# Token-to-partition layout changed from chunk-major to interleaved across all stages, with wider contiguous DMA rows

A Trainium2 kernel in raw Bass, reviewed for correctness before it was run.

## The reference

~~~python
import numpy as np
import jax
import jax.numpy as jnp
def _softmax(x, axis=-1):
    return jax.nn.softmax(x, axis=axis)
def _gelu(x):
    return jax.nn.gelu(x, approximate=True)
def _silu(x):
    return jax.nn.silu(x)
def _sigmoid(x):
    return jax.nn.sigmoid(x)
def _layernorm(x, axis=-1, eps=1e-05):
    m = jnp.mean(x, axis=axis, keepdims=True)
    v = jnp.var(x, axis=axis, keepdims=True)
    return (x - m) / jnp.sqrt(v + eps)
def _scatter_add(tgt, idx, src, axis=0):
    return tgt.at[idx].add(src)
def _segment_sum(src, seg, n):
    return jax.ops.segment_sum(src, seg, n)
kernel_name = 'mk_prb_d1_jaxref_r8_7efaf9'
def setup_inputs(seed: int=0):
    np.random.seed(seed)
    _w = jnp.asarray
    def _L0_attn_setup():
        import jax, jax.numpy as jnp
        import numpy as np
        import math
        N_HEADS = 16
        FACTOR = 5
        key = jax.random.key(seed)
        ks = jax.random.split(key, 9)
        B, T, D = (2, 256, 128)
        s = D ** (-0.5)
        return {'x': jax.random.normal(ks[0], (B, T, D), dtype=jnp.float32), 'Wq': jax.random.normal(ks[1], (D, D), dtype=jnp.float32) * s, 'bq': jnp.zeros((D,), dtype=jnp.float32), 'Wk': jax.random.normal(ks[2], (D, D), dtype=jnp.float32) * s, 'bk': jnp.zeros((D,), dtype=jnp.float32), 'Wv': jax.random.normal(ks[3], (D, D), dtype=jnp.float32) * s, 'bv': jnp.zeros((D,), dtype=jnp.float32), 'Wo': jax.random.normal(ks[4], (D, D), dtype=jnp.float32) * s, 'bo': jnp.zeros((D,), dtype=jnp.float32)}
    _L0_attn_in = _L0_attn_setup()
    def _L0_ffn_setup():
        import jax, jax.numpy as jnp
        import numpy as np
        import math
        MAX_NORM = 0.95
        CURVATURE = 1.0
        TOP_K = 2
        EPS = 1e-07
        def _project_to_ball(x):
            norm = jnp.clip(jnp.linalg.norm(x, axis=-1, keepdims=True), EPS, None)
            scale = jnp.where(norm > MAX_NORM, MAX_NORM / norm, jnp.ones_like(norm))
            return x * scale
        key = jax.random.key(seed)
        ks = jax.random.split(key, 8)
        B, N, D, E, F = (2, 256, 128, 8, 512)
        x = jax.random.normal(ks[0], (B, N, D), dtype=jnp.float32)
        c = jax.random.normal(ks[1], (E, D), dtype=jnp.float32)
        centroids = c / jnp.linalg.norm(c, axis=-1, keepdims=True) * 0.5
        Wp = jax.random.normal(ks[2], (D, D), dtype=jnp.float32) * 0.02
        bp = jnp.zeros((D,), dtype=jnp.float32)
        W1 = jax.random.normal(ks[3], (E, D, F), dtype=jnp.float32) * 0.02
        b1 = jnp.zeros((E, F), dtype=jnp.float32)
        W2 = jax.random.normal(ks[4], (E, F, D), dtype=jnp.float32) * 0.02
        b2 = jnp.zeros((E, D), dtype=jnp.float32)
        return {'x': x, 'centroids': centroids, 'Wp': Wp, 'bp': bp, 'W1': W1, 'b1': b1, 'W2': W2, 'b2': b2}
    _L0_ffn_in = _L0_ffn_setup()
    _d = {'L0_attn_x': _L0_attn_in['x'], 'L0_attn_Wq': _L0_attn_in['Wq'], 'L0_attn_bq': _L0_attn_in['bq'], 'L0_attn_Wk': _L0_attn_in['Wk'], 'L0_attn_bk': _L0_attn_in['bk'], 'L0_attn_Wv': _L0_attn_in['Wv'], 'L0_attn_bv': _L0_attn_in['bv'], 'L0_attn_Wo': _L0_attn_in['Wo'], 'L0_attn_bo': _L0_attn_in['bo'], 'L0_ffn_centroids': _L0_ffn_in['centroids'], 'L0_ffn_Wp': _L0_ffn_in['Wp'], 'L0_ffn_bp': _L0_ffn_in['bp'], 'L0_ffn_W1': _L0_ffn_in['W1'], 'L0_ffn_b1': _L0_ffn_in['b1'], 'L0_ffn_W2': _L0_ffn_in['W2'], 'L0_ffn_b2': _L0_ffn_in['b2']}
    _x0 = _d['L0_attn_x']
    _d['L0_attn_x'] = jax.random.normal(jax.random.fold_in(jax.random.key(seed), 1), (32, 256, 128), dtype=_x0.dtype)
    del _x0
    return _d
def reference(L0_attn_x, L0_attn_Wq, L0_attn_bq, L0_attn_Wk, L0_attn_bk, L0_attn_Wv, L0_attn_bv, L0_attn_Wo, L0_attn_bo, L0_ffn_centroids, L0_ffn_Wp, L0_ffn_bp, L0_ffn_W1, L0_ffn_b1, L0_ffn_W2, L0_ffn_b2):
    def _L0_attn_ref(x, Wq, bq, Wk, bk, Wv, bv, Wo, bo):
        import jax, jax.numpy as jnp
        import numpy as np
        import math
        N_HEADS = 16
        FACTOR = 5
        B, T, D = x.shape
        H = N_HEADS
        Hd = D // H
        scale = Hd ** (-0.5)
        def proj(W, b):
            return (x @ W + b).reshape(B, T, H, Hd).transpose(0, 2, 1, 3)
        q = proj(Wq, bq)
        k = proj(Wk, bk)
        v = proj(Wv, bv)
        q_norm = jnp.sum(jnp.abs(q), axis=-1)
        u = min(int(FACTOR * math.log(T)), T)
        _, index = jax.lax.top_k(q_norm, u)
        scores = jnp.einsum('bhqd,bhkd->bhqk', q, k) * scale
        causal = jnp.tril(jnp.ones((T, T), dtype=bool))
        scores = jnp.where(causal, scores, -jnp.inf)
        sel_scores = jnp.take_along_axis(scores, index[..., None], axis=2)
        sel_attn = jax.nn.softmax(sel_scores, axis=-1)
        sel_out = jnp.einsum('bhut,bhtd->bhud', sel_attn, v)
        attn_output = jnp.zeros_like(q)
        bI = jnp.arange(B)[:, None, None]
        hI = jnp.arange(H)[None, :, None]
        attn_output = attn_output.at[bI, hI, index].set(sel_out)
        out = attn_output.transpose(0, 2, 1, 3).reshape(B, T, D)
        return out @ Wo + bo
    def _L0_ffn_ref(x, centroids, Wp, bp, W1, b1, W2, b2):
        import jax, jax.numpy as jnp
        import numpy as np
        import math
        MAX_NORM = 0.95
        CURVATURE = 1.0
        TOP_K = 2
        EPS = 1e-07
        def _project_to_ball(x):
            norm = jnp.clip(jnp.linalg.norm(x, axis=-1, keepdims=True), EPS, None)
            scale = jnp.where(norm > MAX_NORM, MAX_NORM / norm, jnp.ones_like(norm))
            return x * scale
        B, N, D = x.shape
        E = centroids.shape[0]
        x_hyper = _project_to_ball(x @ Wp + bp)
        c_proj = _project_to_ball(centroids)
        x_norm_sq = jnp.sum(x_hyper * x_hyper, axis=-1)
        c_norm_sq = jnp.sum(c_proj * c_proj, axis=-1)
        x_norm_sq = jnp.clip(x_norm_sq, None, 0.99)
        c_norm_sq = jnp.clip(c_norm_sq, None, 0.99)
        dot = jnp.einsum('bnd,ed->bne', x_hyper, c_proj)
        diff_sq = jnp.maximum(x_norm_sq[..., None] + c_norm_sq - 2.0 * dot, 0.0)
        denom = (1.0 - x_norm_sq)[..., None] * (1.0 - c_norm_sq) + EPS
        arg = jnp.clip(1.0 + 2.0 * diff_sq / denom, 1.0 + EPS, None)
        dist = jnp.arccosh(arg)
        routing_logits = -dist / math.sqrt(CURVATURE)
        top_v, top_i = jax.lax.top_k(routing_logits, TOP_K)
        top_w = jax.nn.softmax(top_v, axis=-1)
        comb = jnp.sum(jax.nn.one_hot(top_i, E, dtype=x.dtype) * top_w[..., None], axis=2)
        h = jax.nn.gelu(jnp.einsum('bnd,edf->bnef', x, W1) + b1, approximate=False)
        y = jnp.einsum('bnef,efd->bned', h, W2) + b2
        out = jnp.einsum('bne,bned->bnd', comb, y)
        return out
    x = L0_attn_x
    xn = _layernorm(x, axis=-1)
    x = x + _L0_attn_ref(xn, L0_attn_Wq, L0_attn_bq, L0_attn_Wk, L0_attn_bk, L0_attn_Wv, L0_attn_bv, L0_attn_Wo, L0_attn_bo) + _L0_ffn_ref(xn, L0_ffn_centroids, L0_ffn_Wp, L0_ffn_bp, L0_ffn_W1, L0_ffn_b1, L0_ffn_W2, L0_ffn_b2)
    return x
_drawn_inputs = setup_inputs
def setup_inputs(seed=0):
    import zlib
    import numpy as np
    out = dict(_drawn_inputs(seed))
    spreads = {'L0_attn_bq': (0.0, 0.1),
     'L0_attn_bk': (0.0, 0.8),
     'L0_attn_bv': (0.0, 0.1),
     'L0_attn_bo': (0.0, 0.1),
     'L0_ffn_bp': (0.0, 0.1),
     'L0_ffn_b1': (0.0, 0.451),
     'L0_ffn_b2': (0.0, 0.1)}
    factors = {}
    for name, (base, spread) in spreads.items():
        noise = np.random.default_rng([zlib.crc32(name.encode()), seed]).standard_normal(out[name].shape)
        drawn = base * np.exp(spread * noise) if base else spread * noise
        out[name] = jnp.asarray(drawn.astype(out[name].dtype))
    for name, factor in factors.items():
        out[name] = (out[name] * factor).astype(out[name].dtype)
    return out
~~~

## The kernel before

This version passed the check below.

Parts that the change does not touch are left out, as marked.

~~~python
import concourse.bass as bass
from concourse import mybir
from contextlib import ExitStack
import math
F32 = mybir.dt.float32
F32R = mybir.dt.float32r
BF16 = mybir.dt.bfloat16
I32 = mybir.dt.int32
U32 = mybir.dt.uint32
ALU = mybir.AluOpType
ACT = mybir.ActivationFunctionType
AX = mybir.AxisListType
P = 128
B, T, D = 32, 256, 128
H, HD = 16, 8
TOP_Q = min(int(5 * math.log(T)), T)
E, F = 8, 512
LN_EPS, EPS, MAX_NORM, MAX_SQ = 1e-5, 1e-7, 0.95, 0.99
TC = T // P
NT = B * TC
NTOK = B * T
HG = 4
NG = H // HG
SL = HG * TOP_Q
NS = H * TOP_Q
GB = P // H
QB = B // GB
FC = F // P
TILE = 256
PT_TILES = 2 * NTOK // TILE + E
LIST = PT_TILES * TILE
XW = D + 1
NOWHERE = 1 << 20
SCALE = HD ** -0.5
BC = 8
WM = 4 * F + BC
WSLOTS = 4
SLOT_TILES = PT_TILES // WSLOTS
INIT = 9
BIG = 1e30
G0 = 2 * D
X0 = G0 + E
NP = X0 + D
KEEP = X0
BO0 = NP
NBR = NP + D
# ... lines 47 to 55 left out
class Nth:
# ... lines 57 to 70 left out
    def upto(self, lag=0, each=1, part=None, ring=1):
        off = self.off - lag
        within = each if part is None else part + 1
        return self.it * (self.size // ring * each) + (off // ring * each + within)
    def carry(self, eng, carried):
        if not self.known:
            eng.sem_inc(carried, 1)
class Space:
    def __init__(self, nc, stack, stage):
        self.nc, self.stack, self.stage = nc, stack, stage
    def sb(self, name, shape, dt=F32):
        return self.stack.enter_context(self.nc.sbuf_tensor(f"{self.stage}_{name}", shape, dt))
    def ps(self, name, shape, dt=F32):
        return self.stack.enter_context(self.nc.psum_tensor(f"{self.stage}_{name}", shape, dt))
    def sem(self, name):
        return self.stack.enter_context(self.nc.semaphore(f"{self.stage}_{name}"))
def ds(start, size):
    return bass.ds(start, size)
def prepare(nc, k, early, a):
    with ExitStack() as stack:
# ... lines 91 to 128 left out
        def _(sp):
            for dst, src in loads:
                sp.dma_start(dst, src).then_inc(loaded, 16)
            for j in range(2):
                early.load(sp, Nth(0, j, 2, B // 2))
            sp.wait_ge(loaded, 16 * len(loads))
            sp.wait_ge(parts_ready, 1)
            for j in range(3):
# ... lines 137 to 139 left out
        def _(g):
            chain = Chain(g, chain_g)
            g.memset(k.expert_bias[:, :, FC + 1:BC], 0.0)
            g.memset(mhalf[:, :], -0.5)
            g.memset(k.pow_mhalf[:, :], -0.5)
            g.memset(k.pow_half[:, :], 0.5)
            g.memset(ones_f[:, :], 1.0)
            g.memset(k.ident[:, :], 0.0)
            g.memset(head_mask[:, :, :, :], 1.0)
            g.memset(k.minus_rest[:, :], -1.0)
            g.memset(k.later[:, :], -BIG)
            g.memset(k.ones_bf[:, :], 1.0)
            g.iota(ramp_i[:, :], pattern=[[1, T]], base=0, channel_multiplier=0)
            g.iota(k.expert_id[:, :], pattern=[[1, E]], base=0, channel_multiplier=0,
                   allow_small_or_imprecise_dtypes=True)
            g.iota(k.tile_start[:, :], pattern=[[TILE, PT_TILES]], base=0, channel_multiplier=0,
                   allow_small_or_imprecise_dtypes=True)
            g.iota(k.token_id[:, :, :], pattern=[[P, NT], [NTOK, 2]], base=0, channel_multiplier=1)
            g.iota(k.token_in_batch[:, :], pattern=[[P, TC]], base=0, channel_multiplier=1,
                   allow_small_or_imprecise_dtypes=True)
            g.memset(k.unused[:, :, 0:D], 0.0)
            chain(g.iota(k.unused[:, :, D].bitcast(I32), pattern=[[0, INIT]], base=NOWHERE, channel_multiplier=0))
            g.tensor_copy(k.token_row[:, :], ramp_i[:, :])
            g.affine_select(out=k.later[:, :], in_=k.later[:, :], compare_op=ALU.is_ge, fill=0.0,
                            base=-1, pattern=[[1, T]], channel_multiplier=-1)
            g.affine_select(out=k.ident[:, :], in_=k.ident[:, :], compare_op=ALU.not_equal, fill=1.0,
                            base=0, pattern=[[-1, P]], channel_multiplier=1)
            g.affine_select(out=k.minus_rest[:, :], in_=k.minus_rest[:, :], compare_op=ALU.is_ge, fill=0.0,
                            base=0, pattern=[[-1, P]], channel_multiplier=1)
            chain(g.affine_select(out=head_mask[:, :, :, :], in_=head_mask[:, :, :, :], compare_op=ALU.is_ge, fill=0.0,
                                  base=0, pattern=[[-HD * HG, NG], [-HD, HG], [0, TOP_Q]], channel_multiplier=1))
            chain(g.affine_select(out=head_mask[:, :, :, :], in_=head_mask[:, :, :, :], compare_op=ALU.is_ge, fill=0.0,
                                  base=HD - 1, pattern=[[HD * HG, NG], [HD, HG], [0, TOP_Q]], channel_multiplier=-1))
            g.tensor_tensor(pair_mask[:, :, :], head_mask[:, 0:2, :, :].rearrange("p g j r -> p g (j r)"),
# ... lines 174 to 177 left out
        def _(v):
            chain = Chain(v, chain_v)
            v.wait_ge(loaded, 16 * len(loads))
            chain(v.tensor_tensor(cent_sq[:, :], cent[:, :], cent[:, :], ALU.mult))
            chain(v.tensor_reduce(cn[:, 0:1], cent_sq[:, :], AX.X, ALU.add))
# ... lines 183 to 206 left out
        def _(pe):
            pe.wait_ge(consts, 1)
            pe.wait_ge(loaded, 16 * len(loads))
            pe.wait_ge(cproj_ready, 1)
            pe.transpose(ps_wt[:, :], k.w_proj[:, X0:NP], k.ident[:, :])
            pe.transpose(ps_b[:, :], bias_rows[:, :], k.ident[0:NB1 + 2, 0:NB1 + 2])
            pe.transpose(ps_ct[:, :], cent_sq[:, :], k.ident[0:E, 0:E]).then_inc(tposed, 1)
            pe.wait_ge(t_copied, 1)
            pe.matmul(ps_m[:, 0, :], wp_t[:, :], c_t[:, :], start=True, stop=True)
            pe.matmul(ps_m[:, 1, :], ones_f[:, :], c_tsq[:, :], start=True, stop=True)
            pe.matmul(ps_m[0:1, 2, :], k.b_cols[:, 1:2], c_t[:, :], start=True, stop=True).then_inc(products, 1)
class Early:
    def __init__(self, nc, s, a):
        self.x_in = s.sb("x_in", [P, 2, 2, TC, D])
        self.x_loaded = [s.sem(f"x_loaded{i}") for i in range(2)]
        self.x_d = a["x"].rearrange("(w b) (c p) d -> p w (b c) d", p=P, b=2)
    def load(self, eng, pair):
        i = pair.mod(2)
        eng.dma_start(self.x_in[:, i, :, :, :].rearrange("p b c d -> p (b c) d"),
                      self.x_d[:, ds(pair.n, 1), :, :].rearrange("p w c d -> p (w c) d")).then_inc(self.x_loaded[i], 16)
def project(nc, k, early, a):
    XR = 4
    with ExitStack() as stack:
        s = Space(nc, stack, "project")
        xn = s.sb("xn", [P, XR, TC, D])
        xn_t = s.sb("xn_t", [P, 2, T])
        stats = s.sb("stats", [P, 2, TC, 6])
        mv = s.sb("mv", [P, XR, TC, 2])
        var = s.sb("var", [P, 2, TC])
# ... lines 236 to 240 left out
        ps_pr = [s.ps(f"ps_pr{i}", [P, TC, 512]) for i in range(2)]
        ps_k = [s.ps(f"ps_k{i}", [P, T]) for i in range(2)]
        xn_stored, w_loaded, w_stored = ([s.sem(f"{n}{i}") for i in range(2)] for n in ("xn_stored", "w_loaded", "w_stored"))
        (bias_stored, w_hi_made, w_made, stats_made, aggregated, var_ready, rstd_ready, xn_made, x_tposed, xt_copied,
         projected, kept) = (s.sem(n) for n in (
            "bias_stored", "w_hi_made", "w_made", "stats_made", "aggregated", "var_ready", "rstd_ready", "xn_made",
            "x_tposed", "xt_copied", "projected", "kept"))
        block = stack.enter_context(nc.Block())
        x_in, x_loaded = early.x_in, early.x_loaded
        xn_d = k.xn_dram[:, :].rearrange("(w c p) d -> p w c d", p=P, c=2 * TC)
        w1_d = a["W1"].rearrange("e d (u c f) -> d e u c f", u=2, c=2)
        w2_d = a["W2"].rearrange("e (u c f) d -> f e u c d", u=2, c=2)
        ws_d = k.w_dram[:, 0:4 * F].rearrange("(e p) (q u f) -> p e q u f", p=P, q=4, u=2)
        assert B // 2 == E * 2 and FC == 4
        turns = B // XR
        first, last_batch = Nth(0, 0, XR, B), Nth(turns - 1, XR - 1, XR, B)
        def pair_of(b):
            return Nth(b.it, b.off // 2, 2, B // 2)
        def batches(eng, step):
            for off in range(XR):
                step(Nth(0, off, XR, B))
# ... lines 262 to 267 left out
        def _(sp):
# ... lines 269 to 277 left out
                i = w.mod(2)
                sp.wait_ge(w_made, w.upto())
                sp.dma_start(ws_d[:, ds(w.it + w.off // 2, 1), :, w.mod(2), :].rearrange("p e q f -> p (e q) f"),
                             w_split[:, i, :, :, :].rearrange("p n a m -> p (n a) m").bitcast(F32)).then_inc(w_stored[i], 16)
            sp.dma_start(k.w_dram[:, 4 * F:WM].rearrange("(e p) m -> p e m", p=P), k.expert_bias[:, :, :]).then_inc(bias_stored, 16)
            load_w(pair_of(first))
            def step(w):
                i = w.mod(2)
                sp.wait_ge(xn_made, w.upto(each=2))
                sp.dma_start(xn_d[:, ds(w.n, 1), :, :].rearrange("p w c d -> p (w c) d"),
                             xn[:, 2 * i:2 * i + 2, :, :].rearrange("p b c d -> p (b c) d")).then_inc(xn_stored[i], 16)
                if w.plus(2).exists:
                    early.load(sp, w.plus(2))
                if w.after(1):
                    store_w(w.plus(-1))
                if w.plus(1).exists:
                    load_w(w.plus(1))
            for off in range(2):
                step(Nth(0, off, 2, B // 2))
            with sp.Fori(1, turns - 1) as it:
# ... lines 298 to 303 left out
            for i in range(2):
                sp.wait_ge(xn_stored[i], 16 * (B // 4))
                sp.wait_ge(w_stored[i], 16 * (B // 4))
        @block.gpsimd
        def _(g):
# ... lines 309 to 317 left out
            def step(b):
                if b.plus(3).exists:
                    root(b.plus(3))
                if b.mod(2) == 0:
# ... lines 322 to 325 left out
                    if w.after(2):
                        g.wait_ge(w_stored[i], w.upto(lag=2, each=16, ring=2))
                    g.tensor_tensor(w_split[:, i, :, 1, :], w_raw[:, i, :, :], w_split[:, i, :, 0, :].bitcast(F32), ALU.subtract
                                    ).then_inc(w_made, 1)
            batches(g, step)
        @block.vector
        def _(v):
            def moments(b):
                i, x = b.mod(2), b.mod(XR)
                v.wait_ge(x_loaded[x // 2], pair_of(b).upto(each=16, ring=2))
                for c in range(TC):
                    last = v.bn_stats(stats[:, i, c, :], x_in[:, x // 2, x % 2, c, :])
# ... lines 338 to 345 left out
            def norm(b):
                i, x = b.mod(2), b.mod(XR)
                if b.after(XR):
                    v.wait_ge(xn_stored[x // 2], pair_of(b).upto(lag=2, each=16, ring=2))
                    v.wait_ge(x_tposed, b.upto(lag=XR))
                v.wait_ge(rstd_ready, b.upto())
# ... lines 352 to 397 left out
        def _(act):
# ... lines 399 to 405 left out
            def step(b):
# ... lines 407 to 409 left out
                if i == 0:
                    w = pair_of(b)
                    act.wait_ge(w_loaded[w.mod(2)], w.upto(each=32, ring=2))
                    if w.after(2):
                        act.wait_ge(w_stored[w.mod(2)], w.upto(lag=2, each=16, ring=2))
                    act.activation(w_split[:, w.mod(2), :, 0, :], w_raw[:, w.mod(2), :, :], ACT.Copy).then_inc(w_hi_made, 1)
                act.wait_ge(projected, b.upto())
                act.activation(k.qvg[:, ds(b.n * TC, TC), :], ps_pr[i][:, :, 0:KEEP], ACT.Copy)
# ... lines 418 to 423 left out
def route(nc, k):
    with ExitStack() as stack:
# ... lines 426 to 460 left out
        def _(sp):
            for t in range(shares):
                sp.dma_start(rows_d[:, t, :], k.unused[:, :, :].rearrange("p n c -> p (n c)")).then_inc(rows_inited, 16)
            sp.wait_ge(idx_made, 1)
            sp.dma_start(k.idx_dram[:, :].rearrange("(g p) r -> p g r", p=P), idx_f[:, :, :]).then_inc(idx_stored, 16)
# ... lines 466 to 470 left out
        def _(pe):
# ... lines 472 to 476 left out
            pe.wait_ge(both_ready, 1)
            pair_mask = both[:, :, :].rearrange("p n e -> p (n e)")
            pe.matmul(ps_rank[:, :], k.minus_rest[:, :], pair_mask, start=True, stop=True)
            pe.matmul(ps_cnt[:, :], k.ones_bf[:, :], pair_mask, start=True, stop=True).then_inc(ranked, 1)
            pe.wait_ge(idx_loaded, 16)
            pe.transpose(ps_idx[0:SL, :], idx_rows[:, :], k.ident[:, :]).then_inc(idx_tposed, 1)
        @block.scalar
        def _(act):
            act.wait_ge(qn_tposed, 1)
            act.activation(qn_t[:, :, :], ps_qn[:, :, :], ACT.Copy).then_inc(qn_copied, 1)
        @block.gpsimd
        def _(g):
            g.wait_ge(n2_ready, 1)
            g.tensor_tensor(xs[:, :], n2[:, :], k.pow_mhalf[:, 0:NT], ALU.pow).then_inc(xs_ready, 1)
        @block.vector
        def _(v):
            chain = Chain(v, chain_v)
            dots = k.qvg[:, :, G0:X0]
            def over_experts(ap):
# ... lines 496 to 498 left out
            v.tensor_scalar(n2[:, :], k.norm_sq[:, :], EPS * EPS, None, ALU.max).then_inc(n2_ready, 1)
            v.wait_ge(qn_copied, 1)
            for r in range(0, TOP_Q, 8):
                for g in range(QB):
# ... lines 503 to 563 left out
def attend(nc, k, a):
    with ExitStack() as stack:
# ... lines 566 to 593 left out
            "idx_loaded", "x_loaded", "rows_loaded", "rows_sent"))
        (pick_made, q_gathered, q_masked, scored, maxed, exped, p_tposed,
         p_copied, valued, o_masked, o_turned, sel_made, placed, at_copied, out_made, based, back_made,
         inverted, ids_staged, tile_links, apart_made, back_too) = (s.sem(n) for n in (
            "pick_made", "q_gathered", "q_masked", "scored", "maxed",
            "exped", "p_tposed", "p_copied", "valued", "o_masked", "o_turned", "sel_made", "placed", "at_copied",
            "out_made", "based", "back_made", "inverted", "ids_staged", "tile_links", "apart_made",
            "back_too"))
        block = stack.enter_context(nc.Block())
        x_d = a["x"].rearrange("b (c p) d -> p b c d", p=P)
        xn_d = k.xn_dram[:, :].rearrange("(b c p) d -> p b c d", p=P, c=TC)
        idx_d = k.idx_dram[:, :].rearrange("(b h) r -> b (h r)", h=H)
        first, last_batch = Nth(0, 0, B, B), Nth(0, B - 1, B, B)
        def batches(step):
            for off in range(B):
                step(Nth(0, off, B, B))
        def v_of(b, c, g):
            n = b.n * TC + c
            return k.qvg[:, n:n + 1, D + 32 * g:D + 32 * (g + 1)].rearrange("p o d -> p (o d)")
        def hot_of(b, c, g):
            halves = pick[:, b.mod(2), c, g * SL:(g + 1) * SL].bitcast(BF16)
            return halves.rearrange("p (s w) -> p s w", w=2)[:, :, 1]
        @block.sync
        def _(sp):
            def load_x(b):
                i = b.mod(2)
                if b.after(2):
                    sp.wait_ge(based, b.upto(lag=2))
                sp.dma_start(x_in[:, i, :, :], x_d[:, ds(b.n, 1), :, :].rearrange("p b c d -> p (b c) d")
                             ).then_inc(x_loaded[i], 16)
            def load_idx(b):
                i = b.mod(2)
                if b.after(2):
                    sp.wait_ge(pick_made, b.upto(lag=2))
                sp.dma_start(idx_row[:, i, :], idx_d[ds(b.n, 1), :].to_broadcast([P, NS])).then_inc(idx_loaded[i], 16)
            def load_rows(b):
                i = b.mod(2)
                if b.after(2):
                    sp.wait_ge(rows_sent[i], b.upto(lag=2, each=64, ring=2))
                for j in range(2):
                    sp.dma_start(row_out[:, i, :, j, 0:D], xn_d[:, ds(b.n, 1), :, :].rearrange("p b c d -> p (b c) d")
                                 ).then_inc(rows_loaded[i], 16)
            load_idx(first)
            load_idx(first.plus(1))
# ... lines 638 to 648 left out
        def _(g):
            def scatter(b):
                i = b.mod(2)
                if b.after(2):
                    g.wait_ge(rows_sent[i], b.upto(lag=2, each=64, ring=2))
                g.tensor_copy(place_b[:, i, :, :], k.place[:, ds(b.n * 2, 2), :]).then_inc(ids_staged, 1)
                g.tensor_copy(row_out[:, i, :, :, D].bitcast(U32), k.token_id[:, ds(b.n * 2, 2), :]).then_inc(ids_staged, 1)
                g.wait_ge(rows_loaded[i], b.upto(each=32, ring=2))
                g.wait_ge(ids_staged, b.upto(each=2))
                for c in range(TC):
# ... lines 659 to 666 left out
        def _(v):
            def select(b, c):
                i = b.mod(2)
                if c == 0:
                    v.wait_ge(idx_loaded[i], b.upto(each=16, ring=2))
                    if b.after(2):
                        v.wait_ge(q_gathered, b.upto(lag=2))
# ... lines 674 to 683 left out
            def maxes(b):
# ... lines 685 to 688 left out
                for half in range(2):
                    v.tensor_reduce(minus_max[:, i, 2 * half:2 * half + 2], ps_s[:, 2 * half:2 * half + 2, :], AX.X, ALU.max,
                                    negate=True).then_inc(maxed, 1)
            def mask_o(b):
                i = b.mod(2)
# ... lines 694 to 751 left out
        def _(act):
# ... lines 753 to 762 left out
            def exps(b, half):
                i = b.mod(2)
                act.wait_ge(maxed, b.upto(each=2, part=half))
                if half == 0:
                    if b.after(2):
# ... lines 768 to 773 left out
            def attention(b):
                act.wait_ge(placed, b.upto())
                if b.after(2):
                    act.wait_ge(out_made, b.upto(lag=2))
                act.activation(at[:, b.mod(2), :], ps_at, ACT.Copy).then_inc(at_copied, 1)
            def turned(b, half):
                i = b.mod(2)
                act.wait_ge(p_tposed, b.upto(each=2, part=half))
                if half == 0 and b.after(2):
                    act.wait_ge(valued, b.upto(lag=2))
                act.activation(p_t[:, i, :, half * 2 * SL:(half + 1) * 2 * SL], ps_p[half], ACT.Copy).then_inc(p_copied, 1)
            exps(first, 0)
            exps(first, 1)
# ... lines 787 to 800 left out
        def _(pe):
# ... lines 802 to 811 left out
                        dims = slice(32 * g, 32 * (g + 1))
                        last = pe.matmul(ps_q[dims, :], k.qvg[:, n:n + 1, dims].rearrange("p o d -> p (o d)"),
                                         pick[:, i, c, g * SL:(g + 1) * SL], start=(c == 0), stop=(c == TC - 1))
                last.then_inc(q_gathered, 1)
            def scores(b):
                i = b.mod(2)
                if b.after(1):
                    pe.wait_ge(exped, b.upto(lag=1, each=2))
                for g in range(NG):
                    pe.matmul(ps_s[:, g, :], hot_of(b, 0, g), k.later[:, :], start=True, stop=False)
                    pe.matmul(ps_s[:, g, P:T], hot_of(b, 1, g), k.later[:, 0:P], start=False, stop=False)
                pe.wait_ge(q_masked, b.upto())
                for g in range(NG):
                    dims = slice(32 * g, 32 * (g + 1))
                    last = pe.matmul(ps_s[:, g, :], q_sel[dims, i, :], k.k_t[dims, b.n * T:(b.n + 1) * T], start=False, stop=True)
                last.then_inc(scored, 1)
            def turn(b, half):
                i = b.mod(2)
                pe.wait_ge(exped, b.upto(each=2, part=half))
                if b.after(1):
                    pe.wait_ge(p_copied, b.upto(lag=1, each=2, part=half))
                if half and b.plus(1).exists:
                    pe.wait_ge(q_masked, b.plus(1).upto())
# ... lines 835 to 893 left out
def experts(nc, k, a):
    RING = 8
    WR = WSLOTS
    with ExitStack() as stack:
# ... lines 898 to 916 left out
        ps_y = s.ps("ps_y", [P, TILE])
        ps_r = s.ps("ps_r", [P, 2, D])
        rows_loaded = [s.sem(f"rows_loaded{i}") for i in range(RING)]
        scattered = [s.sem(f"scattered{i}") for i in range(RING)]
        w1_loaded, w2_loaded = ([s.sem(f"{n}{i}") for i in range(WR)] for n in ("w1_loaded", "w2_loaded"))
        x_tposed, x_hi_made, x_made, upped, gelued, h_hi_made, h_made, downed, y_made, y_tposed, y_copied = (s.sem(n) for n in (
            "x_tposed", "x_hi_made", "x_made", "upped", "gelued", "h_hi_made", "h_made", "downed", "y_made", "y_tposed",
            "y_copied"))
        block = stack.enter_context(nc.Block())
        rows_d = k.rows_dram[:, :].rearrange("(w m h p) c -> p w m h c", w=WR, h=2, p=P)
        w_d = k.w_dram[:, :].rearrange("(e p) m -> p e m", p=P)
        def tiles(eng, step):
            turns = PT_TILES // RING
            for off in range(RING):
                step(Nth(0, off, RING, PT_TILES))
            with eng.Fori(1, turns - 1) as it:
                for off in range(RING):
                    step(Nth(it, off, RING, PT_TILES))
            for off in range(RING):
                step(Nth(turns - 1, off, RING, PT_TILES))
        def in_slot(j):
            return j.it * (RING // WR) + j.off // WR
        first = Nth(0, 0, RING, PT_TILES)
        last_tile = Nth(PT_TILES // RING - 1, RING - 1, RING, PT_TILES)
        @block.sync
        def _(sp):
            def load_weights(j):
# ... lines 944 to 947 left out
                if j.after(WR):
                    sp.wait_ge(upped, j.upto(lag=WR, each=2))
                    j.carry(sp, k.carried_s)
                with sp.If(e != before):
                    sp.dma_start(w[:, i, 0:2 * F].bitcast(F32),
                                 w_d[:, ds(e, 1), 0:2 * F].rearrange("p e m -> p (e m)")).then_inc(w1_loaded[i], 16)
                with sp.Else():
                    sp.sem_inc(w1_loaded[i], 16)
                if j.after(WR):
                    sp.wait_ge(y_made, j.upto(lag=WR))
                    j.carry(sp, k.carried_s)
                with sp.If(e != before):
                    sp.dma_start(w[:, i, 2 * F:WM].bitcast(F32),
                                 w_d[:, ds(e, 1), 2 * F:WM].rearrange("p e m -> p (e m)")).then_inc(w2_loaded[i], 16)
                with sp.Else():
                    sp.sem_inc(w2_loaded[i], 16)
            tiles(sp, load_weights)
        @block.gpsimd
        def _(g):
# ... lines 967 to 969 left out
            def step(j):
# ... lines 971 to 973 left out
                for h_ in range(2):
                    g.indirect_dma_start(out=k.y_dram[:, :], out_offset=bass.IndirectOffsetOnAxis(ap=dest[:, r, h_:h_ + 1], axis=0),
                                         in_=y_rows[:, r, h_, :], in_offset=None,
                                         bounds_check=bound, oob_is_err=False).then_inc(scattered[r], 16)
            tiles(g, step)
            for r in range(RING):
                g.wait_ge(scattered[r], 32 * (PT_TILES // RING))
        @block.tensor
        def _(pe):
            def turn_in(j):
                r = j.mod(RING)
                pe.wait_ge(rows_loaded[r], j.upto(each=16, ring=RING))
                if j.after(1):
                    pe.wait_ge(x_made, j.upto(lag=1))
# ... lines 988 to 994 left out
            def up(j):
                i, n = j.mod(2), j.mod(WR)
                pe.wait_ge(x_made, j.upto())
                pe.wait_ge(w1_loaded[n], j.upto(each=16, ring=WR))
                for c in range(FC):
                    if c % 2 == 0:
                        if j.after(2):
                            pe.wait_ge(gelued, j.upto(lag=2, each=2, part=c // 2))
                    col = slice(c * P, (c + 1) * P)
                    last = three(ps_h[i][:, c, :], w1[:, n, 0, col], w1[:, n, 1, col],
# ... lines 1005 to 1007 left out
            def down(j):
                i, n = j.mod(2), j.mod(WR)
                if j.after(1):
                    pe.wait_ge(y_made, j.upto(lag=1))
                pe.wait_ge(w2_loaded[n], j.upto(each=16, ring=WR))
                for c in range(FC):
                    if c % 2 == 0:
                        pe.wait_ge(h_made, j.upto(each=2, part=c // 2))
                    last = three(ps_y[:, :], w2[:, n, 0, c, :], w2[:, n, 1, c, :],
                                 h_hi[:, i, c, :], h_lo[:, i, c, :], c == 0, c == FC - 1)
# ... lines 1018 to 1036 left out
            down(last_tile)
            turn_out(last_tile.plus(-1))
            turn_out(last_tile)
        @block.scalar
        def _(act):
            def load_rows(j):
                r = j.mod(RING)
                if j.after(RING):
                    act.wait_ge(y_copied, j.upto(lag=RING))
                act.dma_start(rows[:, r, :, :], rows_d[:, j.mod(WR), ds(in_slot(j), 1), :, :].rearrange("p m h c -> p (m h) c")
                             ).then_inc(rows_loaded[r], 16)
            load_rows(first)
            load_rows(first.plus(1))
            def step(j):
                if j.plus(2).exists:
                    load_rows(j.plus(2))
                i, n = j.mod(2), j.mod(WR)
                act.wait_ge(w2_loaded[n], j.upto(each=16, ring=WR))
                for half in range(2):
                    part = slice(2 * half, 2 * half + 2)
                    act.wait_ge(upped, j.upto(each=2, part=half))
                    if j.after(2):
                        act.wait_ge(h_made, j.upto(lag=2, each=2, part=half))
                    for c in range(2 * half, 2 * half + 2):
                        last = act.activation(h[:, i, c, :], ps_h[i][:, c, :], ACT.Gelu, bias=bias[:, n, c:c + 1])
                    last.then_inc(gelued, 1)
                    act.wait_ge(gelued, j.upto(each=2, part=half))
                    if j.after(2):
                        act.wait_ge(downed, j.upto(lag=2))
                    act.activation(h_hi[:, i, part, :], h[:, i, part, :], ACT.Copy).then_inc(h_hi_made, 1)
            tiles(act, step)
        @block.vector
        def _(v):
# ... lines 1070 to 1077 left out
            def h_low(j):
                i = j.mod(2)
                for half in range(2):
                    part = slice(2 * half, 2 * half + 2)
                    v.wait_ge(h_hi_made, j.upto(each=2, part=half))
                    if half == 0:
                        if j.after(2):
# ... lines 1085 to 1087 left out
            def y_add(j):
                i, n = j.mod(2), j.mod(WR)
                v.wait_ge(downed, j.upto())
                v.wait_ge(w2_loaded[n], j.upto(each=16, ring=WR))
                if j.after(2):
                    v.wait_ge(y_tposed, j.upto(lag=2))
                v.tensor_scalar(y_t[:, i, :], ps_y[:, :], bias[:, n, FC:FC + 1], None, ALU.add).then_inc(y_made, 1)
            def y_copy(j):
                r = j.mod(RING)
                v.wait_ge(y_tposed, j.upto())
                if j.after(RING):
                    v.wait_ge(scattered[r], j.upto(lag=RING, each=32, ring=RING))
                v.tensor_copy(dest[:, r, :], rows[:, r, :, D].bitcast(U32))
                v.tensor_copy(y_rows[:, r, :, :], ps_r[:, :, :]).then_inc(y_copied, 1)
# ... lines 1102 to 1118 left out
            chain(v.tensor_tensor(usum[:, :], u[:, 0, :], u[:, 1, :], ALU.add))
            chain(v.reciprocal(usum[:, :], usum[:, :]))
            for j in range(2):
                v.tensor_tensor(k.pair_weight[:, j, :], u[:, j, :], usum[:, :], ALU.mult)
def combine(nc, k, out):
    N = 4
    steps, YR = NT // N, 4
    with ExitStack() as stack:
        s = Space(nc, stack, "combine")
        y = s.sb("y", [P, YR, 2, N, D])
        part = s.sb("part", [P, 2, N, D])
        part2 = s.sb("part2", [P, 2, N, D])
        res = s.sb("res", [P, YR, N, D])
        loaded = [s.sem(f"loaded{i}") for i in range(YR)]
        stored = [s.sem(f"stored{i}") for i in range(YR)]
        first_made, both_made, added = (s.sem(n) for n in ("first_made", "both_made", "added"))
        block = stack.enter_context(nc.Block())
        y_d = k.y_dram[:, :].rearrange("(s n p) d -> p s n d", s=2, p=P)
        out_d = out.rearrange("b (c p) d -> p (b c) d", p=P)
        def each_step(eng, step):
            for off in range(YR):
                step(Nth(0, off, YR, steps))
            with eng.Fori(1, steps // YR) as it:
                for off in range(YR):
                    step(Nth(it, off, YR, steps))
        @block.sync
        def _(sp):
            def step(b):
                i = b.mod(YR)
                if b.after(YR):
                    sp.wait_ge(added, b.upto(lag=YR))
                for j in range(2):
                    sp.dma_start(y[:, i, j, :, :], y_d[:, j, ds(b.n * N, N), :]).then_inc(loaded[i], 16)
            each_step(sp, step)
        @block.vector
        def _(v):
            def step(b):
                i = b.mod(YR)
                v.wait_ge(loaded[i], b.upto(each=32, ring=YR))
                v.wait_ge(first_made, b.upto())
                for n in range(N):
                    last = v.scalar_tensor_tensor(
                        part2[:, b.mod(2), n, :], y[:, i, 1, n, :], k.pair_weight[:, 1, ds(b.n * N + n, 1)],
                        part[:, b.mod(2), n, :], ALU.mult, ALU.add)
                last.then_inc(both_made, 1)
                v.wait_ge(both_made, b.upto())
                if b.after(YR):
                    v.wait_ge(stored[i], b.upto(lag=YR, each=16, ring=YR))
                v.tensor_tensor(res[:, i, :, :], part2[:, b.mod(2), :, :], k.qvg[:, ds(b.n * N, N), 0:D], ALU.add
                                ).then_inc(added, 1)
            each_step(v, step)
        @block.scalar
        def _(act):
            def step(b):
                i = b.mod(YR)
                act.wait_ge(loaded[i], b.upto(each=32, ring=YR))
                if b.after(2):
                    act.wait_ge(both_made, b.upto(lag=2))
                for n in range(N):
                    last = act.activation(part[:, b.mod(2), n, :], y[:, i, 0, n, :], ACT.Copy,
                                          scale=k.pair_weight[:, 0, ds(b.n * N + n, 1)])
                last.then_inc(first_made, 1)
                if b.after(1):
                    store(b.plus(-1))
            def store(b):
                i = b.mod(YR)
                act.wait_ge(added, b.upto())
                act.dma_start(out_d[:, ds(b.n * N, N), :], res[:, i, :, :]).then_inc(stored[i], 16)
            each_step(act, step)
            store(Nth(steps // YR - 1, YR - 1, YR, steps))
            for i in range(YR):
                act.wait_ge(stored[i], 16 * (steps // YR))
class Kept:
    def __init__(self, nc, s):
        self.w_proj = s.sb("w_proj", [D, NP])
        self.wk = s.sb("wk", [D, D])
        self.wo = s.sb("wo", [D, D])
        self.b_cols = s.sb("b_cols", [P, 2])
        self.expert_bias = s.sb("expert_bias", [P, E, BC])
        self.bias3 = s.sb("bias3", [3, NBR], BF16)
        self.ident = s.sb("ident", [P, P])
        self.minus_rest = s.sb("minus_rest", [P, P], BF16)
        self.ones_bf = s.sb("ones_bf", [P, P], BF16)
        self.own_mask = s.sb("own_mask", [P, SL])
        self.q_mask = s.sb("q_mask", [P, SL])
        self.later = s.sb("later", [P, T], BF16)
        self.expert_id = s.sb("expert_id", [P, E])
        self.tile_start = s.sb("tile_start", [1, PT_TILES])
        self.token_id = s.sb("token_id", [P, NT, 2], I32)
        self.token_in_batch = s.sb("token_in_batch", [P, TC])
        self.token_row = s.sb("token_row", [P, T])
        self.unused = s.sb("unused", [P, INIT, XW])
        self.pow_mhalf = s.sb("pow_mhalf", [P, NT])
        self.pow_half = s.sb("pow_half", [P, 2 * NT])
        self.cent_sq = s.sb("cent_sq", [P, E])
# ... lines 1214 to 1227 left out
        self.xn_dram = nc.dram_tensor("xn_scratch", (NTOK, D), F32).ap()
        self.y_dram = nc.dram_tensor("y_scratch", (2 * NTOK, D), F32).ap()
        self.rows_dram = nc.dram_tensor("rows_scratch", (LIST, XW), F32).ap()
        self.w_dram = nc.dram_tensor("w_scratch", (E * P, WM), F32).ap()
        self.idx_dram = nc.dram_tensor("idx_scratch", (B * H, TOP_Q), F32).ap()
# ... lines 1233 to 1245 left out
_INS = ["L0_attn_x", "L0_attn_Wq", "L0_attn_bq", "L0_attn_Wk", "L0_attn_bk", "L0_attn_Wv", "L0_attn_bv", "L0_attn_Wo",
        "L0_attn_bo", "L0_ffn_centroids", "L0_ffn_Wp", "L0_ffn_bp", "L0_ffn_W1", "L0_ffn_b1", "L0_ffn_W2", "L0_ffn_b2"]
def kernel(**inputs):
# ... lines 1249 to 1253 left out
    for name in _INS:
        x = _np.ascontiguousarray(inputs[name])
        arrays[f"in_{name}"] = x
        args[name.split("_")[-1]] = nc.dram_tensor(f"in_{name}", x.shape, mybir.dt.from_np(x.dtype), kind="ExternalInput").ap()
    out = nc.dram_tensor("out_0", (B, T, D), F32, kind="ExternalOutput").ap()
# ... lines 1259 to 1262 left out
~~~

## The change

Each partition now holds two neighbouring tokens of a batch: chunk `c` on partition `p` is token `p*TC + c`, where it used to be `c*P + p`. Loads of x, traffic through the normalised-x scratch, expert-row loads, combine loads and output stores can then move longer contiguous runs per partition. The index constants, causal mask and top-k input are rebuilt for the new order. The expert output scratch is reordered so that one DMA per combine step brings both expert results.

~~~diff
--- before.py
+++ after.py
@@ -146,23 +146,25 @@
             g.memset(ones_f[:, :], 1.0)
             g.memset(k.ident[:, :], 0.0)
             g.memset(head_mask[:, :, :, :], 1.0)
             g.memset(k.minus_rest[:, :], -1.0)
-            g.memset(k.later[:, :], -BIG)
+            g.memset(k.later[:, :, :], -BIG)
             g.memset(k.ones_bf[:, :], 1.0)
-            g.iota(ramp_i[:, :], pattern=[[1, T]], base=0, channel_multiplier=0)
+            g.iota(ramp_i[:, :].rearrange("p (c n) -> p c n", c=TC), pattern=[[1, TC], [TC, P]], base=0, channel_multiplier=0)
             g.iota(k.expert_id[:, :], pattern=[[1, E]], base=0, channel_multiplier=0,
                    allow_small_or_imprecise_dtypes=True)
             g.iota(k.tile_start[:, :], pattern=[[TILE, PT_TILES]], base=0, channel_multiplier=0,
                    allow_small_or_imprecise_dtypes=True)
-            g.iota(k.token_id[:, :, :], pattern=[[P, NT], [NTOK, 2]], base=0, channel_multiplier=1)
-            g.iota(k.token_in_batch[:, :], pattern=[[P, TC]], base=0, channel_multiplier=1,
+            g.iota(k.token_id[:, :, :].rearrange("p (b c) j -> p b c j", c=TC), pattern=[[2 * T, B], [2, TC], [1, 2]], base=0,
+                   channel_multiplier=2 * TC)
+            g.iota(k.token_in_batch[:, :], pattern=[[1, TC]], base=0, channel_multiplier=TC,
                    allow_small_or_imprecise_dtypes=True)
             g.memset(k.unused[:, :, 0:D], 0.0)
             chain(g.iota(k.unused[:, :, D].bitcast(I32), pattern=[[0, INIT]], base=NOWHERE, channel_multiplier=0))
             g.tensor_copy(k.token_row[:, :], ramp_i[:, :])
-            g.affine_select(out=k.later[:, :], in_=k.later[:, :], compare_op=ALU.is_ge, fill=0.0,
-                            base=-1, pattern=[[1, T]], channel_multiplier=-1)
+            later = k.later[:, :, :].rearrange("p c (m n) -> p c m n", m=TC)
+            g.affine_select(out=later, in_=later, compare_op=ALU.is_ge, fill=0.0,
+                            base=-1, pattern=[[-1, TC], [1, TC], [TC, P]], channel_multiplier=-TC)
             g.affine_select(out=k.ident[:, :], in_=k.ident[:, :], compare_op=ALU.not_equal, fill=1.0,
                             base=0, pattern=[[-1, P]], channel_multiplier=1)
             g.affine_select(out=k.minus_rest[:, :], in_=k.minus_rest[:, :], compare_op=ALU.is_ge, fill=0.0,
                             base=0, pattern=[[-1, P]], channel_multiplier=1)
@@ -218,13 +220,13 @@
 class Early:
     def __init__(self, nc, s, a):
         self.x_in = s.sb("x_in", [P, 2, 2, TC, D])
         self.x_loaded = [s.sem(f"x_loaded{i}") for i in range(2)]
-        self.x_d = a["x"].rearrange("(w b) (c p) d -> p w (b c) d", p=P, b=2)
+        self.x_d = a["x"].rearrange("(w b) (p c) d -> p w b (c d)", p=P, b=2)
     def load(self, eng, pair):
         i = pair.mod(2)
-        eng.dma_start(self.x_in[:, i, :, :, :].rearrange("p b c d -> p (b c) d"),
-                      self.x_d[:, ds(pair.n, 1), :, :].rearrange("p w c d -> p (w c) d")).then_inc(self.x_loaded[i], 16)
+        eng.dma_start(self.x_in[:, i, :, :, :].rearrange("p b c d -> p b (c d)"),
+                      self.x_d[:, ds(pair.n, 1), :, :].rearrange("p w b m -> p (w b) m")).then_inc(self.x_loaded[i], 16)
 def project(nc, k, early, a):
     XR = 4
     with ExitStack() as stack:
         s = Space(nc, stack, "project")
@@ -246,9 +248,9 @@
             "bias_stored", "w_hi_made", "w_made", "stats_made", "aggregated", "var_ready", "rstd_ready", "xn_made",
             "x_tposed", "xt_copied", "projected", "kept"))
         block = stack.enter_context(nc.Block())
         x_in, x_loaded = early.x_in, early.x_loaded
-        xn_d = k.xn_dram[:, :].rearrange("(w c p) d -> p w c d", p=P, c=2 * TC)
+        xn_d = k.xn_dram[:, :].rearrange("(w b p c) d -> p w b (c d)", p=P, b=2, c=TC)
         w1_d = a["W1"].rearrange("e d (u c f) -> d e u c f", u=2, c=2)
         w2_d = a["W2"].rearrange("e (u c f) d -> f e u c d", u=2, c=2)
         ws_d = k.w_dram[:, 0:4 * F].rearrange("(e p) (q u f) -> p e q u f", p=P, q=4, u=2)
         assert B // 2 == E * 2 and FC == 4
@@ -283,10 +285,10 @@
             load_w(pair_of(first))
             def step(w):
                 i = w.mod(2)
                 sp.wait_ge(xn_made, w.upto(each=2))
-                sp.dma_start(xn_d[:, ds(w.n, 1), :, :].rearrange("p w c d -> p (w c) d"),
-                             xn[:, 2 * i:2 * i + 2, :, :].rearrange("p b c d -> p (b c) d")).then_inc(xn_stored[i], 16)
+                sp.dma_start(xn_d[:, ds(w.n, 1), :, :].rearrange("p w b m -> p (w b) m"),
+                             xn[:, 2 * i:2 * i + 2, :, :].rearrange("p b c d -> p b (c d)")).then_inc(xn_stored[i], 16)
                 if w.plus(2).exists:
                     early.load(sp, w.plus(2))
                 if w.after(1):
                     store_w(w.plus(-1))
@@ -482,9 +484,10 @@
             pe.transpose(ps_idx[0:SL, :], idx_rows[:, :], k.ident[:, :]).then_inc(idx_tposed, 1)
         @block.scalar
         def _(act):
             act.wait_ge(qn_tposed, 1)
-            act.activation(qn_t[:, :, :], ps_qn[:, :, :], ACT.Copy).then_inc(qn_copied, 1)
+            act.activation(qn_t[:, :, :].rearrange("p g (n c) -> p g c n", c=TC),
+                           ps_qn[:, :, :].rearrange("p g (c n) -> p g c n", c=TC), ACT.Copy).then_inc(qn_copied, 1)
         @block.gpsimd
         def _(g):
             g.wait_ge(n2_ready, 1)
             g.tensor_tensor(xs[:, :], n2[:, :], k.pow_mhalf[:, 0:NT], ALU.pow).then_inc(xs_ready, 1)
@@ -599,10 +602,10 @@
             "exped", "p_tposed", "p_copied", "valued", "o_masked", "o_turned", "sel_made", "placed", "at_copied",
             "out_made", "based", "back_made", "inverted", "ids_staged", "tile_links", "apart_made",
             "back_too"))
         block = stack.enter_context(nc.Block())
-        x_d = a["x"].rearrange("b (c p) d -> p b c d", p=P)
-        xn_d = k.xn_dram[:, :].rearrange("(b c p) d -> p b c d", p=P, c=TC)
+        x_d = a["x"].rearrange("b (p c) d -> p b c d", p=P)
+        xn_d = k.xn_dram[:, :].rearrange("(b p c) d -> p b c d", p=P, c=TC)
         idx_d = k.idx_dram[:, :].rearrange("(b h) r -> b (h r)", h=H)
         first, last_batch = Nth(0, 0, B, B), Nth(0, B - 1, B, B)
         def batches(step):
             for off in range(B):
@@ -618,10 +621,10 @@
             def load_x(b):
                 i = b.mod(2)
                 if b.after(2):
                     sp.wait_ge(based, b.upto(lag=2))
-                sp.dma_start(x_in[:, i, :, :], x_d[:, ds(b.n, 1), :, :].rearrange("p b c d -> p (b c) d")
-                             ).then_inc(x_loaded[i], 16)
+                sp.dma_start(x_in[:, i, :, :].rearrange("p c d -> p (c d)"),
+                             x_d[:, ds(b.n, 1), :, :].rearrange("p b c d -> p (b c d)")).then_inc(x_loaded[i], 16)
             def load_idx(b):
                 i = b.mod(2)
                 if b.after(2):
                     sp.wait_ge(pick_made, b.upto(lag=2))
@@ -817,10 +820,10 @@
                 i = b.mod(2)
                 if b.after(1):
                     pe.wait_ge(exped, b.upto(lag=1, each=2))
                 for g in range(NG):
-                    pe.matmul(ps_s[:, g, :], hot_of(b, 0, g), k.later[:, :], start=True, stop=False)
-                    pe.matmul(ps_s[:, g, P:T], hot_of(b, 1, g), k.later[:, 0:P], start=False, stop=False)
+                    pe.matmul(ps_s[:, g, :], hot_of(b, 0, g), k.later[:, 0, :], start=True, stop=False)
+                    pe.matmul(ps_s[:, g, :], hot_of(b, 1, g), k.later[:, 1, :], start=False, stop=False)
                 pe.wait_ge(q_masked, b.upto())
                 for g in range(NG):
                     dims = slice(32 * g, 32 * (g + 1))
                     last = pe.matmul(ps_s[:, g, :], q_sel[dims, i, :], k.k_t[dims, b.n * T:(b.n + 1) * T], start=False, stop=True)
@@ -922,9 +925,9 @@
         x_tposed, x_hi_made, x_made, upped, gelued, h_hi_made, h_made, downed, y_made, y_tposed, y_copied = (s.sem(n) for n in (
             "x_tposed", "x_hi_made", "x_made", "upped", "gelued", "h_hi_made", "h_made", "downed", "y_made", "y_tposed",
             "y_copied"))
         block = stack.enter_context(nc.Block())
-        rows_d = k.rows_dram[:, :].rearrange("(w m h p) c -> p w m h c", w=WR, h=2, p=P)
+        rows_d = k.rows_dram[:, :].rearrange("(w m p h) c -> p w m (h c)", w=WR, h=2, p=P)
         w_d = k.w_dram[:, :].rearrange("(e p) m -> p e m", p=P)
         def tiles(eng, step):
             turns = PT_TILES // RING
             for off in range(RING):
@@ -1042,10 +1045,10 @@
             def load_rows(j):
                 r = j.mod(RING)
                 if j.after(RING):
                     act.wait_ge(y_copied, j.upto(lag=RING))
-                act.dma_start(rows[:, r, :, :], rows_d[:, j.mod(WR), ds(in_slot(j), 1), :, :].rearrange("p m h c -> p (m h) c")
-                             ).then_inc(rows_loaded[r], 16)
+                act.dma_start(rows[:, r, :, :].rearrange("p h c -> p (h c)"),
+                              rows_d[:, j.mod(WR), ds(in_slot(j), 1), :].rearrange("p m x -> p (m x)")).then_inc(rows_loaded[r], 16)
             load_rows(first)
             load_rows(first.plus(1))
             def step(j):
                 if j.plus(2).exists:
@@ -1124,18 +1127,19 @@
     N = 4
     steps, YR = NT // N, 4
     with ExitStack() as stack:
         s = Space(nc, stack, "combine")
-        y = s.sb("y", [P, YR, 2, N, D])
+        y = s.sb("y", [P, YR, N, 2, D])
         part = s.sb("part", [P, 2, N, D])
         part2 = s.sb("part2", [P, 2, N, D])
         res = s.sb("res", [P, YR, N, D])
         loaded = [s.sem(f"loaded{i}") for i in range(YR)]
         stored = [s.sem(f"stored{i}") for i in range(YR)]
         first_made, both_made, added = (s.sem(n) for n in ("first_made", "both_made", "added"))
         block = stack.enter_context(nc.Block())
-        y_d = k.y_dram[:, :].rearrange("(s n p) d -> p s n d", s=2, p=P)
-        out_d = out.rearrange("b (c p) d -> p (b c) d", p=P)
+        y_d = k.y_dram[:, :].rearrange("(b p m) d -> p b (m d)", p=P, m=2 * TC)
+        out_d = out.rearrange("b (p c) d -> p b (c d)", p=P)
+        NB = N // TC
         def each_step(eng, step):
             for off in range(YR):
                 step(Nth(0, off, YR, steps))
             with eng.Fori(1, steps // YR) as it:
@@ -1146,20 +1150,20 @@
             def step(b):
                 i = b.mod(YR)
                 if b.after(YR):
                     sp.wait_ge(added, b.upto(lag=YR))
-                for j in range(2):
-                    sp.dma_start(y[:, i, j, :, :], y_d[:, j, ds(b.n * N, N), :]).then_inc(loaded[i], 16)
+                sp.dma_start(y[:, i, :, :, :].rearrange("p (b c) j d -> p b (c j d)", c=TC), y_d[:, ds(b.n * NB, NB), :]
+                             ).then_inc(loaded[i], 16)
             each_step(sp, step)
         @block.vector
         def _(v):
             def step(b):
                 i = b.mod(YR)
-                v.wait_ge(loaded[i], b.upto(each=32, ring=YR))
+                v.wait_ge(loaded[i], b.upto(each=16, ring=YR))
                 v.wait_ge(first_made, b.upto())
                 for n in range(N):
                     last = v.scalar_tensor_tensor(
-                        part2[:, b.mod(2), n, :], y[:, i, 1, n, :], k.pair_weight[:, 1, ds(b.n * N + n, 1)],
+                        part2[:, b.mod(2), n, :], y[:, i, n, 1, :], k.pair_weight[:, 1, ds(b.n * N + n, 1)],
                         part[:, b.mod(2), n, :], ALU.mult, ALU.add)
                 last.then_inc(both_made, 1)
                 v.wait_ge(both_made, b.upto())
                 if b.after(YR):
@@ -1170,21 +1174,21 @@
         @block.scalar
         def _(act):
             def step(b):
                 i = b.mod(YR)
-                act.wait_ge(loaded[i], b.upto(each=32, ring=YR))
+                act.wait_ge(loaded[i], b.upto(each=16, ring=YR))
                 if b.after(2):
                     act.wait_ge(both_made, b.upto(lag=2))
                 for n in range(N):
-                    last = act.activation(part[:, b.mod(2), n, :], y[:, i, 0, n, :], ACT.Copy,
+                    last = act.activation(part[:, b.mod(2), n, :], y[:, i, n, 0, :], ACT.Copy,
                                           scale=k.pair_weight[:, 0, ds(b.n * N + n, 1)])
                 last.then_inc(first_made, 1)
                 if b.after(1):
                     store(b.plus(-1))
             def store(b):
                 i = b.mod(YR)
                 act.wait_ge(added, b.upto())
-                act.dma_start(out_d[:, ds(b.n * N, N), :], res[:, i, :, :]).then_inc(stored[i], 16)
+                act.dma_start(out_d[:, ds(b.n * NB, NB), :], res[:, i, :, :].rearrange("p (b c) d -> p b (c d)", c=TC)).then_inc(stored[i], 16)
             each_step(act, step)
             store(Nth(steps // YR - 1, YR - 1, YR, steps))
             for i in range(YR):
                 act.wait_ge(stored[i], 16 * (steps // YR))
@@ -1200,9 +1204,9 @@
         self.minus_rest = s.sb("minus_rest", [P, P], BF16)
         self.ones_bf = s.sb("ones_bf", [P, P], BF16)
         self.own_mask = s.sb("own_mask", [P, SL])
         self.q_mask = s.sb("q_mask", [P, SL])
-        self.later = s.sb("later", [P, T], BF16)
+        self.later = s.sb("later", [P, TC, T], BF16)
         self.expert_id = s.sb("expert_id", [P, E])
         self.tile_start = s.sb("tile_start", [1, PT_TILES])
         self.token_id = s.sb("token_id", [P, NT, 2], I32)
         self.token_in_batch = s.sb("token_in_batch", [P, TC])
~~~

## The check

The check is the build for the chip, then a run in the instruction-level simulator with its race detector on. The run must end, and the outputs must be finite and agree with the reference within bounds. The ways it can end:

A. it passes
B. a data race: two accesses to the same memory (SBUF, PSUM or DRAM) that nothing orders, a PSUM bank conflict among them
C. a semaphore race: a wait that different increments can meet, or an increment or clear that is not ordered with a wait and can change what the wait sees
D. deadlock or hang: instructions wait on each other for ever, whether the build finds the cycle, the simulator stops, or the run times out
E. NaN or inf turns up in an output or on the way
F. wrong values: finite, but they differ from the reference by more than the check allows
G. a read of memory that was never written or still holds another tile's data, or an access out of bounds
H. the build refuses the kernel: no space, an operand or instruction that the hardware rules do not allow, or a check of the builder such as low-precision accumulation
I. the chip stops the program with an error

## The review, before the run

The main risk is a place that still assumes the old token order, so the mapping is followed through every stage first.

**Project.** `x_d` with `"(w b) (p c) d -> p w b (c d)"` puts token 2p+c at `x_in[p, .., c, :]`. Both DMA sides are [128, 2, 256]. `xn_d` as `(w b p c)` keeps `xn_dram` rows in natural token order, and attend reads them back as `(b p c)`. Transposed columns, and so `k_t` columns, become c*128+n for token 2n+c.

**Top-k.** `ps_qn` columns follow c*128+n. The copy writes `"p g (n c) -> p g c n"` from `"p g (c n) -> p g c n"`, so `qn_t` column 2n+c receives token 2n+c. Indices are therefore real token numbers, and tie order is unchanged. Both views are [128, 4, 2, 128], which is three free dimensions.

**Gather and placement.** `token_in_batch` is c + 2p, matching `pick` against `qvg[:, b*TC+c]`. `token_row` at column c*128+n is c + 2n, so an equality with the index selects the matching column of `ps_at`. Cutting that into 128-column chunks gives partition n, chunk c, as `x_in` and `qvg` hold it. Probability columns and `v_of` also agree by chunk.

**Causal mask.** The select keeps -BIG where -1 - 2p - c + m + 2n >= 0, which is key > query.
- Query 2p+c = 5 (p=2, c=1) and key 5 (n=2, m=1) gives -1, so 0. Key 6 (n=3, m=0) gives 0, so it is masked.
- Both chunks can now mask any column, and the second matmul was widened from `P:T` to all 256 columns.
- The one-hot is nonzero in only one chunk, so nothing is masked twice.
- The start/accumulate order per `g` is as before. If two groups share a bank, the written-bits behaviour is also as before.

**Expert list.** `rows_d` as `(w m p h)` only permutes rows inside a 256-row tile. Each row carries its destination in column D, and `dest` and `y_rows` use the same p, h. The initial fill is uniform, so its order does not matter. The DMA is [128, 258] on both sides.

**Destination ids.** `token_id` = 512b + 4p + 2c + j. Its maximum is 15872 + 508 + 2 + 1 = 16383, the last row of `y_dram`, and the map is a bijection. All rows are therefore written and no two scatters collide. `y_d` as `(b p m)` with m = 2c+j matches `y[:, i, n, j, :]` with n = (b c).

**Combine semaphores.** There is one load per step, adding 16 to `loaded[i]`. Both readers changed to `each=16`, so turn `it` waits for 16(it+1), which is 16 to 64 over four turns. `y` reuse is still held by `added`, which follows the vector read and, through `first_made`, the scalar read. `stored` still rises 16 per store, with a final wait of 64. `res` and `out_d` are both [128, 2, 256], and `ds(b.n * NB, NB)` covers 32 batches in 16 steps.

**Other semaphores.** Early x, `xn_stored`, attend's `x_loaded` and the expert `rows_loaded` still get one 16 per DMA. `rows_sent` is not touched.

**Build.** `"p b c d -> p (b c d)"` merges a one-long dimension whose stride does not match. Existing code already does that in `w_d[:, ds(e, 1), ...]` and in `v_of`. The three-term iota and select patterns have the same rank as `head_mask`'s select. `later` grows by 512 bytes per partition. A rough sum of kept tensors and the expert stage is about 199 KiB, below the roughly 208 KiB that the Trainium skill's SBUF page gives as usable.

**Numerics.** Projections and query norms use the same sums per token, so selection and routing do not move. Only softmax and value sums are reordered.

**Least trust.** The hidden code that builds the placement one-hot and fills `ps_qn` deserves the least trust, since both must use chunk-major columns. The old plain copy into `qn_t` and the old natural-order `token_row` imply that they do.

A 89%, B 2%, C 1%, D 1%, E 0.5%, F 3.5%, G 0.5%, H 2%, I 0.5%.

Forecast: A

## The result

The version passed the check. It also gave the right result on a Trainium2 chip.

## Which parts matter

Each of these was run through the same check:

- the change without its part at lines 222 to 486 (from `self.x_d = a["x"].rearrange("(w b) (c p) d -> p w (b c) d", p=P, b=2)`) of the kernel before: gave wrong values ("output 0 (32, 256, 128): relative error 1.729e-01 (under 2e-2 is asked for); farthest at (19, 1, 59): -0.35362035036087036 for 1.3877249956130981")
- the change without its part at lines 603 to 822 (from `x_d = a["x"].rearrange("b (c p) d -> p b c d", p=P)`) of the kernel before: was refused by the build ("AssertionError: matmul output free dimension mismatch: expected 512 (rhs free dimension), but got 256 /   line 1247, in program: attend(nc, k, a) /   line 803, in attend: @block.tensor")
- the change without its part at lines 1150 to 1161 (from `for j in range(2):`) of the kernel before: was refused by the build ("IndexError: too many indices for AP: access pattern is 3-dimensional, but 4 were indexed /   line 1148, in combine: @block.sync /   line 1156, in _: each_step(sp, step)")

## Why

The change renames tokens. Chunk `c` on partition `p` was token `c*P + p` and is now token `p*TC + c`. The result is right because the tables, views and scratch rows that name a token agree with this rule; those printed were checked against it, and the rest are in lines left out.

**x and the constants.** `x_d` as `"(w b) (p c) d -> p w b (c d)"` sets the order, and `token_in_batch` with `pattern=[[1, TC]]`, `channel_multiplier=TC` describes it. The run without the part at lines 222 to 486 put the project stage's x back in the old order while the tables and attend's own x load stayed new, and gave wrong values with relative error 1.729e-01. That part also held the `xn_d` and `qn_t` edits, so the run shows the group is needed but does not separate its lines.

**Top-k indices.** Transposed columns are `c*128 + n`. The copy from `"p g (c n) -> p g c n"` into `"p g (n c) -> p g c n"` moves them to `2n + c`. The indices are then real token numbers, which `token_row` and `token_in_batch` are compared with. A plain copy here would select the wrong tokens (not run alone).

**Causal mask.** The select tests `-1 - 2p - c + m + 2n >= 0`, so a key is masked exactly when its token is later than the query. Key columns are `m*128 + n`, so either chunk may have later keys in either half of the row. The second matmul therefore had to grow from `P:T` to the full row. Take query 5, which is p=2, c=1. Key 6 sits in column 3, and a matmul left at `P:T` would not mask it (not run). The run without lines 603 to 822 was refused at build, because `k.later[:, :]` is now 512 wide against an output of 256. It says nothing about the values.

**Written bits in `ps_s`.** The start flags and their order per `g` are the same as in the version that passed, and the widened matmul directly follows the start of its own group. The declaration of `ps_s` is in lines left out.

**Expert output rows.** `token_id` is `512b + 4p + 2c + j`. It runs from 0 to 15872 + 508 + 2 + 1 = 16383 and names each row once. `y_d` as `"(b p m) d -> p b (m d)"` reads `m = 2c + j`, and `y[:, i, n, j, :]` has the same order. `rows_d` only permutes rows within one tile, and each row carries its destination in column `D`.

**Combine semaphores.** A step now issues one load, so `loaded[i]` rises by 16, and both readers wait with `each=16`: 16, 32, 48, 64 over four turns.
- In code order, the sync step of the next turn first passes `added`, then loads. The vector step first passes `loaded`, then `first_made` and `both_made`, then raises `added`.
- Had one reader kept `each=32`, the first turn would wait for 32 with 16 arrived. The second load of that slot would wait for `added`, and neither would move (not run).
- The same chain protects reuse of `y`. The vector waits for `first_made` from the scalar engine and for its own `both_made` before it raises `added`.

The run without lines 1150 to 1161 was refused with "too many indices for AP". It shows only that the load must match the new rank of `y_d`.

**What stays open.** No run isolates the `qn_t` copy, the mask, `token_id` or `rows_d`. The placement code that must agree with them is in lines left out. Nothing shown gives a time, so the gain from longer rows is not established.

## On a chip

A simulator pass leaves open whether the chip treats every view in the same way; the Trainium skill's SBUF page states that an operand takes its partitions from dim 0 alone, and the SBUF views changed here keep `p` first. The reported run on a Trainium2 chip gave the right result, which closes the question for that run; nothing shown covers repeated runs or other inputs.

## The review in hindsight

The forecast was right. The deciding step was following the one rule, token `2p + c`, from the x load through `qn_t`, the mask, the destination ids and the combine view, with numbers: query 5 against keys 5 and 6, the maximum id 16383, and the waits from 16 to 64.

It handled the unseen code well. It reasoned that the old plain copy into `qn_t` and the old natural-order `token_row` imply chunk-major columns in the lines left out, and it named that as the place of least trust.

One real flaw is small. The space estimate, "about 199 KiB", is given without its terms, so a reader cannot check it. The build settled the question instead.

## What to carry to other kernels

When a change renumbers which token sits on which partition, write the new rule as a formula and check each load view, index table, mask and scratch row against it. The run that put back the project stage's old x order and its companions built and ran but gave wrong values, while two other partial versions were stopped by a shape or rank check, so a slip in token order that leaves every shape legal can get through the build. When two loads are merged into one, recount each wait on that semaphore, because increments and waits must change together.
